# Edge phase of the message-passing kernel: ordering the ScalarE and VectorE readers of the output-projection PSUM banks and the PE's reuse of those banks

A Trainium2 kernel in raw Bass, reviewed for correctness before it was run.

## The reference

~~~python
import numpy as np
import jax
import jax.numpy as jnp
def _softmax(x, axis=-1):
    return jax.nn.softmax(x, axis=axis)
def _gelu(x):
    return jax.nn.gelu(x, approximate=True)
def _silu(x):
    return jax.nn.silu(x)
def _sigmoid(x):
    return jax.nn.sigmoid(x)
def _layernorm(x, axis=-1, eps=1e-05):
    m = jnp.mean(x, axis=axis, keepdims=True)
    v = jnp.var(x, axis=axis, keepdims=True)
    return (x - m) / jnp.sqrt(v + eps)
def _scatter_add(tgt, idx, src, axis=0):
    return tgt.at[idx].add(src)
def _segment_sum(src, seg, n):
    return jax.ops.segment_sum(src, seg, n)
kernel_name = 'mk_gnn_resnorm_d1_gnn_r32_07449a'
def setup_inputs(seed: int=0):
    np.random.seed(seed)
    _w = jnp.asarray
    def _rec_inputs():
        import jax
        import jax.numpy as jnp
        _gk = jax.random.key(seed)
        x = -0.0003713 + 1 * jax.random.normal(jax.random.fold_in(_gk, 1), (3125, 128), jnp.float32)
        src = jax.random.randint(jax.random.fold_in(_gk, 2), (50000,), 0, 3125, jnp.int32)
        dst = jnp.minimum((3125 * jax.random.uniform(jax.random.fold_in(_gk, 3), (50000,)) ** 2.0).astype(jnp.int32), 99999)
        _o = jnp.argsort(dst, stable=True)
        src = src[_o]
        dst = dst[_o]
        edge_attr_4 = 0.000669165 + 0.999965 * jax.random.normal(jax.random.fold_in(_gk, 11), (50000, 4), jnp.float32)
        return (x, src, dst, edge_attr_4)
    x, src, dst, edge_attr_4 = _rec_inputs()
    def _L0_gnn_setup():
        import jax, jax.numpy as jnp
        import numpy as np
        N_NODES = 3125
        N_EDGES = 18750
        D = 128
        H = 256
        RAW = 4
        STEPS = 4
        EPS = 1e-05
        def _swish(v):
            return v * jax.nn.sigmoid(v)
        def _layernorm(v, g, b):
            m = jnp.mean(v, axis=-1, keepdims=True)
            var = jnp.var(v, axis=-1, keepdims=True)
            return (v - m) * jax.lax.rsqrt(var + EPS) * g + b
        key = jax.random.key(seed)
        ks = jax.random.split(key, 16)
        def w(k, shape, fan_in):
            return jax.random.normal(k, shape, dtype=jnp.float32) / np.sqrt(fan_in)
        x = jax.random.normal(ks[0], (N_NODES, D), dtype=jnp.float32)
        edge_index = jax.random.randint(ks[1], (2, N_EDGES), 0, N_NODES, dtype=jnp.int32)
        edge_attr_raw = jax.random.normal(ks[2], (N_EDGES, RAW), dtype=jnp.float32)
        return {'x': x, 'edge_index': edge_index, 'edge_attr_raw': edge_attr_raw, 'enc_W': w(ks[3], (RAW, D), RAW), 'enc_b': jnp.zeros((D,), jnp.float32), 'eW1': w(ks[4], (3 * D, H), 3 * D), 'eb1': jnp.zeros((H,), jnp.float32), 'eW2': w(ks[5], (H, D), H), 'eb2': jnp.zeros((D,), jnp.float32), 'eg': jnp.ones((D,), jnp.float32), 'ebeta': jnp.zeros((D,), jnp.float32), 'nW1': w(ks[6], (2 * D, H), 2 * D), 'nb1': jnp.zeros((H,), jnp.float32), 'nW2': w(ks[7], (H, D), H), 'nb2': jnp.zeros((D,), jnp.float32), 'ng': jnp.ones((D,), jnp.float32), 'nbeta': jnp.zeros((D,), jnp.float32)}
    _L0_gnn_all = _L0_gnn_setup()
    _L0_gnn_in = {k: v for k, v in _L0_gnn_all.items() if k in ('enc_W', 'enc_b', 'eW1', 'eb1', 'eW2', 'eb2', 'eg', 'ebeta', 'nW1', 'nb1', 'nW2', 'nb2', 'ng', 'nbeta')}
    del _L0_gnn_all
    return {'x': x, 'src': src, 'dst': dst, 'edge_attr_4': edge_attr_4, 'L0_gnn_enc_W': _L0_gnn_in['enc_W'], 'L0_gnn_enc_b': _L0_gnn_in['enc_b'], 'L0_gnn_eW1': _L0_gnn_in['eW1'], 'L0_gnn_eb1': _L0_gnn_in['eb1'], 'L0_gnn_eW2': _L0_gnn_in['eW2'], 'L0_gnn_eb2': _L0_gnn_in['eb2'], 'L0_gnn_eg': _L0_gnn_in['eg'], 'L0_gnn_ebeta': _L0_gnn_in['ebeta'], 'L0_gnn_nW1': _L0_gnn_in['nW1'], 'L0_gnn_nb1': _L0_gnn_in['nb1'], 'L0_gnn_nW2': _L0_gnn_in['nW2'], 'L0_gnn_nb2': _L0_gnn_in['nb2'], 'L0_gnn_ng': _L0_gnn_in['ng'], 'L0_gnn_nbeta': _L0_gnn_in['nbeta']}
def reference(x, src, dst, edge_attr_4, L0_gnn_enc_W, L0_gnn_enc_b, L0_gnn_eW1, L0_gnn_eb1, L0_gnn_eW2, L0_gnn_eb2, L0_gnn_eg, L0_gnn_ebeta, L0_gnn_nW1, L0_gnn_nb1, L0_gnn_nW2, L0_gnn_nb2, L0_gnn_ng, L0_gnn_nbeta):
    import jax
    import jax.numpy as jnp
    def _L0_gnn_ref(x, edge_index, edge_attr_raw, enc_W, enc_b, eW1, eb1, eW2, eb2, eg, ebeta, nW1, nb1, nW2, nb2, ng, nbeta):
        import jax, jax.numpy as jnp
        import numpy as np
        N_NODES = 3125
        N_EDGES = 18750
        D = 128
        H = 256
        RAW = 4
        STEPS = 4
        EPS = 1e-05
        def _swish(v):
            return v * jax.nn.sigmoid(v)
        def _layernorm(v, g, b):
            m = jnp.mean(v, axis=-1, keepdims=True)
            var = jnp.var(v, axis=-1, keepdims=True)
            return (v - m) * jax.lax.rsqrt(var + EPS) * g + b
        src = edge_index[0]
        dst = edge_index[1]
        edge_attr = _swish(edge_attr_raw @ enc_W + enc_b)
        for _ in range(STEPS):
            e_in = jnp.concatenate([edge_attr, x[src], x[dst]], axis=-1)
            e_upd = _layernorm(_swish(e_in @ eW1 + eb1) @ eW2 + eb2, eg, ebeta)
            edge_attr = edge_attr + e_upd
            agg = jax.ops.segment_sum(edge_attr, dst, num_segments=N_NODES)
            n_in = jnp.concatenate([x, agg], axis=-1)
            x = x + _layernorm(_swish(n_in @ nW1 + nb1) @ nW2 + nb2, ng, nbeta)
        return x
    edge_index = jnp.stack([src, dst])
    x = _layernorm(x + _L0_gnn_ref(x, edge_index, edge_attr_4, L0_gnn_enc_W, L0_gnn_enc_b, L0_gnn_eW1, L0_gnn_eb1, L0_gnn_eW2, L0_gnn_eb2, L0_gnn_eg, L0_gnn_ebeta, L0_gnn_nW1, L0_gnn_nb1, L0_gnn_nW2, L0_gnn_nb2, L0_gnn_ng, L0_gnn_nbeta), axis=-1)
    return x
_drawn_inputs = setup_inputs
def setup_inputs(seed=0):
    import zlib
    import numpy as np
    out = dict(_drawn_inputs(seed))
    spreads = {'L0_gnn_enc_b': (0.0, 0.1),
     'L0_gnn_eb1': (0.0, 0.1),
     'L0_gnn_eb2': (0.0, 0.1),
     'L0_gnn_eg': (1.0, 0.2),
     'L0_gnn_ebeta': (0.0, 0.1),
     'L0_gnn_nb1': (0.0, 0.738),
     'L0_gnn_nb2': (0.0, 0.487),
     'L0_gnn_ng': (1.0, 0.2),
     'L0_gnn_nbeta': (0.0, 0.1)}
    factors = {}
    for name, (base, spread) in spreads.items():
        noise = np.random.default_rng([zlib.crc32(name.encode()), seed]).standard_normal(out[name].shape)
        drawn = base * np.exp(spread * noise) if base else spread * noise
        out[name] = jnp.asarray(drawn.astype(out[name].dtype))
    for name, factor in factors.items():
        out[name] = (out[name] * factor).astype(out[name].dtype)
    return out
~~~

## The kernel before

This version failed with a data race:

~~~text
PsumBankConflict: PSUM bank conflict (core 0): DVE READ(psum) and the earlier Activation READ(psum) both use PSUM bank 4, partitions 0-31, and nothing orders them: the earlier instruction is Activation instruction #537 and engine DVE is only synchronized with Activation instructions through #533. Two engines may not access one 2048-byte PSUM bank within the same 32-partition quadrant at the same time, reads included and whether or not their bytes overlap (here partitions 0-127 on Activation and 0-127 on DVE): the bank is one single-ported RAM per partition and the hardware does not arbitrate. On trn2 the NEFF runs to completion and NRT reports TRAINIUM_NC_ERROR_TYPE_PSUM_COLLISION (NRT_EXEC_COMPLETED_WITH_ERR, code 1004), a colliding read can return corrupted data and a colliding Activation or DVE write is mostly dropped; measured for every pairing of a PE write, an Activation read or write and a DVE read or write in one block, clean across quadrants and across banks. Order the two with a semaphore wait, or put them on different banks. (neuron-cc's scheduler fences such pairs, in a pass concourse does not run; Tile serializes the accesses to each PSUM bank.)
Prior Instruction I-21491 : ACT Activation out=[dt.float32@arena_set+14720:[[26160, 128], [1, 128]], dt.float32@arena_set+22531:[[26160, 128], [1, 1]]] in=[dt.float32@psum_set+2432:[[4096, 128], [1, 128]], 0, 1, 0] func=ActivationFunctionType.Square  update:S[edge_sq]++1
[cut]
~~~

Parts that the change does not touch are left out, as marked.

~~~python
from contextlib import ExitStack
import concourse.bass as bass
from concourse import mybir
F32, F16, F8, I32 = mybir.dt.float32, mybir.dt.float16, mybir.dt.float8e4, mybir.dt.int32
ALU = mybir.AluOpType
ACT = mybir.ActivationFunctionType
AX = mybir.AxisListType
ds = bass.ds
P = 128
N, E = 3125, 50000
D, H, RAW, STEPS, EPS = 128, 256, 4, 4, 1e-5
TPG = 4
GE = TPG * P
G1 = -(-E // GE)
NT = -(-N // P)
NPAD = NT * P
G2 = (E + NT * (GE - 1)) // GE
G2 += G2 % 2
LAST = E - (G1 - 1) * GE
CH = 5
NCH = NT // CH
CW = CH * P
EP, EC = 125, 400
R = 4
R8 = 8
LAG = 4
HALF_N = P // 2
HALF_E = GE // 2
SORT = 15616
SCRATCH = SORT + GE * 12
ARENA = SCRATCH + 4400
RSQRT_SEED = float(0x5F3759DF)
NEWTON = 3
NEWTON_OPS = 2 + 3 * NEWTON
def build_program(nc, x_in, src_in, dst_in, attr_in, enc_W, enc_b, eW1, eb1, eW2, eb2, eg, ebeta,
                  nW1, nb1, nW2, nb2, ng, nbeta, out):
    ctx = ExitStack()
    with ctx:
        def sb(name, shape, dt):
            return ctx.enter_context(nc.sbuf_tensor(name, shape, dt))
        def sem(name):
            return ctx.enter_context(nc.semaphore(name))
        def dram(name, shape, dt):
            return nc.dram_tensor(name, shape, dt, kind="Internal").ap()
# ... lines 45 to 105 left out
        e_new = [take(GE) for _ in range(R)]
        sq = [take(GE) for _ in range(2)]
        rows = [take(TPG * H, F16).rearrange("p (t c) -> p t c", t=TPG) for _ in range(R)]
        q_win = [take(H, F16) for _ in range(R)]
# ... lines 110 to 180 left out
        psum = ctx.enter_context(nc.psum_tensor("psum", [P, 8, 512], F32))
# ... lines 182 to 194 left out
        SU = Sems("setup")
        GS = Sems("general")
        Z = Sems("init")
        ES = Sems("edge")
        ND = Sems("node")
# ... lines 200 to 269 left out
        NW = 16 * (15 + 2 * TPG)
# ... lines 271 to 519 left out
        class Groups:
            U = R
            def __init__(self, S, lo, hi):
                self.S, self.lo, self.hi = S, lo, hi
            def loop(self, eng, body, back, ahead):
                U = self.U
# ... lines 526 to 541 left out
        class Init(Groups):
            def group(self, ap, i, off):
                return ap[ds(R * i + off, 1), :, :].rearrange("a p c -> (a p) c")
            def sp(self, sp):
                S = self.S
# ... lines 547 to 578 left out
            def pe(self, pe):
                S = self.S
# ... lines 581 to 619 left out
            def act(self, act):
                S = self.S
# ... lines 622 to 664 left out
            def pool(self, pool):
                S = self.S
# ... lines 667 to 678 left out
            def dve(self, dve):
                S = self.S
# ... lines 681 to 712 left out
                        dve.wait_ge(S("deg"), c(i, off - 1))
                    dve.wait_ge(S("degm"), c(i, off))
                    dve.tensor_tensor(degree[:, ds(w, P)], degree[:, ds(w, P)], psum[:, 4 + off % 2, 0:P], ALU.add).then_inc(S("deg"), 1)
                def low_attributes(i, off):
                    if not self.has(i, off):
                        return
                    if self.has(i, off - 2):
                        dve.wait_ge(S("encm"), c(i, off - 2))
                    dve.wait_ge(S("atc"), c(i, off))
                    dve.tensor_tensor(at16[off % 2][64:64 + TPG * RAW + 1, :], psum[0:TPG * RAW + 1, off % 2, 0:P],
                                       at16[off % 2][0:TPG * RAW + 1, :], ALU.subtract).then_inc(S("atlo"), 1)
                if self.lo == 0:
                    for k in range(R):
                        dve.memset(at_in[k][:, TPG * RAW:TPG * RAW + 1], 1.0).then_inc(S("one"), 1)
                    for k in range(2):
                        dve.memset(at16[k][0:96, :], 0.0).then_inc(S("one"), 1)
                    dve.wait_ge(S("one"), R + 2)
                rel(0, self.lo)
                low_attributes(0, self.lo)
                def body(i):
                    for j in range(R):
                        if self.runs(i, j):
                            rel(i, j + 1)
                            low_attributes(i, j + 1)
                        matrices_of(i, j)
                        w = window(i, j - 2)
                        add_counts(i, j - 2, w)
                self.loop(dve, body, back=4, ahead=1)
        I1, I2 = Init(Z, 0, G1), Init(Z, G1, G2)
        class Edge(Groups):
            U = R8
            def __init__(self, S, lo, hi, wide):
                super().__init__(S, lo, hi)
                self.wide = wide
            def last_step(self, s):
                return isinstance(s, int) and s == STEPS - 1
            def ring(self, s, i, off, r=R):
                return s * len(range(off % r, G2, r)) + i * (self.U // r) + off // r + 1
            def gathered(self, s, g):
                j = g % R
                n = sum(x % R == j for x in range(self.lo, self.hi))
                before = sum(x % R == j for x in range(self.lo))
                return 16 * TPG * (s * n + g // R + 1 - before)
            def gathered_dyn(self, s, i, off):
                return self.rows_sem(off), self.gathered(s, off % R) + 16 * TPG * (i * (self.U // R) + off // R)
            def rows_sem(self, off):
                return self.S(f"rows{off % R}" if self.lo == 0 else f"extra_rows{off % R}")
            def newton_base(self, s, i, off):
                return (s * (G2 // 2) + i * (self.U // 2) + off // 2) * NEWTON_OPS
            def skip_per_group(self, eng, *names):
                for x in names:
                    eng.sem_inc(self.S(x), G2 - G1)
            def skip_ring(self, eng, name, per_group, r=R):
                for j in range(r):
                    n = sum(g % r == j for g in range(G1, G2))
                    eng.sem_inc(self.S(f"{name}{j}"), per_group * n)
            def skip_sp(self, sp):
                self.skip_ring(sp, "st", 16, R8)
                self.skip_ring(sp, "q", 48)
                self.skip_ring(sp, "oh", 16)
                self.skip_ring(sp, "out", 16)
            def skip_pe(self, pe):
                self.skip_per_group(pe, "transposed", "src", "h", "v", "sum")
            def skip_act(self, act):
                self.skip_per_group(act, "h32", "hh", "eT", "sq", "eh")
            def skip_dve(self, dve):
                self.skip_per_group(dve, "hl", "gu", "scaled", "new", "el", "added")
                dve.sem_inc(self.S("newton"), NEWTON_OPS * (G2 - G1) // 2)
            def sp(self, sp, s):
                S, U = self.S, self.U
                c = lambda i, off: s * G2 + U * i + off + 1
                def group(ap, i, off):
                    return ap[ds(U * i + off, 1), :, :].rearrange("a p c -> (a p) c")
                def load(i, off):
                    if not self.has(i, off):
                        return
                    k, k8 = off % R, off % R8
                    if self.has(i, off - R8):
                        sp.wait_ge(S("new"), c(i, off - R8))
                        sp.wait_ge(S("transposed"), c(i, off - R8))
                        fence(sp)
                    sp.dma_start(st_in[k8].rearrange("p t c -> p (t c)"), group(state, i, off)).then_inc(S(f"st{k8}"), 16)
                    if self.has(i, off - R):
                        sp.wait_ge(S("h"), c(i, off - R))
                        fence(sp)
                    if self.wide:
                        w = sp.value_load(win[0:1, ds(U * i + off, 1)], min_val=0, max_val=N - P)
                        for part in range(2):
                            sp.dma_start(q_win[k][:, part * H:(part + 1) * H],
                                         q_table[ds(w, P), part * H:(part + 1) * H]).then_inc(S(f"q{k}"), 16)
                    else:
                        for h in range(2):
                            w = sp.value_load(half_win[0:1, h, ds(U * i + off, 1)], min_val=0, max_val=2 * (N - HALF_N))
                            sp.dma_start(q_win[k][:, h * H:(h + 1) * H],
                                         q_table.rearrange("n (s e) -> (n s) e", s=2)[ds(w, P), :]).then_inc(S(f"q{k}"), 16)
                    sp.dma_start(oht[k].bitcast(F32), group(matrices, i, off)[:, GE // 4:GE // 2]).then_inc(S(f"q{k}"), 16)
                def load_sum(i, off):
                    if not self.has(i, off):
                        return
                    k = off % R
                    if self.has(i, off - R):
                        sp.wait_ge(S("sum"), c(i, off - R))
                        fence(sp)
                    sp.dma_start(oh[k].bitcast(F32), group(matrices, i, off)[:, 0:GE // 4]).then_inc(S(f"oh{k}"), 16)
                def store(i, off):
                    if not self.has(i, off) or self.last_step(s):
                        return
                    k = off % R
                    sp.wait_ge(S("el"), c(i, off))
                    fence(sp)
                    sp.dma_start(group(state, i, off), st_out[k].rearrange("p t c -> p (t c)")).then_inc(S(f"out{k}"), 16)
                for g in range(self.lo, self.lo + 3):
                    load(0, g)
                def body(i):
                    for j in range(U):
                        if self.runs(i, j):
                            load(i, j + 3)
                        load_sum(i, j - LAG)
                        store(i, j - LAG - 2)
                self.loop(sp, body, back=LAG + 2, ahead=3)
                if not self.last_step(s):
                    for j in range(R):
                        g = max(x for x in range(self.lo, self.hi) if x % R == j)
                        sp.wait_ge(S(f"out{j}"), 16 * self.ring(s, 0, g))
                        fence(sp)
                sp.wait_ge(S("added"), c(0, self.hi - 1))
                fence(sp)
            def pool(self, pool, s):
                S = self.S
                def gather(g):
                    k = g % R
                    if g - R >= self.lo:
                        pool.wait_ge(S("src"), s * G2 + g - R + 1)
                    for t in range(TPG):
                        pool.indirect_dma_start(
                            out=rows[k][:, t, :], out_offset=None, in_=p_table,
                            in_offset=bass.IndirectOffsetOnAxis(ap=idx_all[:, g, t:t + 1], axis=0),
                        ).then_inc(self.rows_sem(g), 16)
                for g in range(self.lo, self.hi):
                    gather(g)
            def pe(self, pe, s):
                S, U = self.S, self.U
                c = lambda i, off: s * G2 + U * i + off + 1
                def turn(i, off):
                    if not self.has(i, off):
                        return
                    k8 = off % R8
                    pe.wait_ge(S(f"st{k8}"), 16 * self.ring(s, i, off, R8))
                    if self.has(i, off - 1):
                        pe.wait_ge(S("eT"), c(i, off - 1))
                    for p in range(2):
                        for t in range(TPG):
                            n = p * TPG + t
                            x = pe.transpose(ps_t[:, n * P:(n + 1) * P], st_in[k8][:, t, p * D:(p + 1) * D], ident16[:, :])
                    x.then_inc(S("transposed"), 1)
                def hidden(i, off):
                    if not self.has(i, off):
                        return
                    k, k2 = off % R, off % 2
                    pe.wait_ge(S(f"q{k}"), 48 * self.ring(s, i, off))
                    if self.has(i, off - 2):
                        pe.wait_ge(S("hh"), c(i, off - 2))
                    fence(pe)
                    if self.wide:
                        for half in range(2):
                            for p in range(2):
                                pe.matmul(ps_h(k2)[:, half, :], q_win[k][:, p * H + half * D:p * H + half * D + D], oht[k],
                                          start=p == 0, stop=False, skip_group_check=True)
                    else:
                        for half in range(2):
                            for h in range(2):
                                pe.matmul(ps_h(k2)[:, half, :].rearrange("q (t p) -> q t p", t=TPG)[:, :, h * HALF_N:(h + 1) * HALF_N],
                                          q_win[k][:, h * H + half * D:h * H + half * D + D],
                                          oht[k].rearrange("q (t p) -> q t p", t=TPG)[:, :, h * HALF_N:(h + 1) * HALF_N],
                                          start=True, stop=False, skip_group_check=True)
                    pe.wait_ge(*self.gathered_dyn(s, i, off))
                    for t in range(TPG):
                        for half in range(2):
                            for p in range(2):
                                x = pe.matmul(ps_h(k2)[:, half, t * P:(t + 1) * P],
                                              rows[k][:, t, p * H + half * D:p * H + half * D + D], ident16[:, :],
                                              start=False, stop=False, skip_group_check=True)
                    x.then_inc(S("src"), 1)
                    pe.wait_ge(S("eT"), c(i, off))
                    for half in range(2):
                        cols = slice(half * D, (half + 1) * D)
                        for w, p in ((w1_hi, 0), (w1_hi, 1), (w1_lo, 0)):
                            x = pe.matmul(ps_h(k2)[:, half, :], w[:, cols], eT[k2][:, p, :],
                                          start=False, stop=w is w1_lo, skip_group_check=True)
                    x.then_inc(S("h"), 1)
                def output(i, off):
                    if not self.has(i, off):
                        return
                    k2 = off % 2
                    if self.has(i, off - 2):
                        pe.wait_ge(S("sq"), c(i, off - 2))
                        pe.wait_ge(S("gu"), c(i, off - 2))
                    pe.matmul(ps_v(k2), ones16[:, :], v_bias[:, :], start=True, stop=False, skip_group_check=True)
                    pe.wait_ge(S("hl"), c(i, off))
                    for t in range(TPG):
                        for half in range(2):
                            for h, w in ((hh, w2_hi), (hh, w2_lo), (hl, w2_hi)):
                                x = pe.matmul(ps_v(k2)[:, t * P:(t + 1) * P], h[k2][:, half, t * P:(t + 1) * P], w[:, half, :],
                                              start=False, stop=half == 1 and h is hl, skip_group_check=True)
                    x.then_inc(S("v"), 1)
                def node_sums(i, off):
                    if not self.has(i, off):
                        return
                    k = off % R
                    pe.wait_ge(S("el"), c(i, off))
                    if self.has(i, off - 1):
                        pe.wait_ge(S("added"), c(i, off - 1))
                    pe.wait_ge(S(f"oh{k}"), 16 * self.ring(s, i, off))
                    fence(pe)
                    for t in range(TPG):
                        for p in range(2):
                            x = pe.matmul(ps_a[:, 0:P], st_out[k][:, t, p * D:(p + 1) * D], oh[k][:, t * P:(t + 1) * P],
                                          start=t == 0 and p == 0, stop=t == TPG - 1 and p == 1, skip_group_check=True)
                    x.then_inc(S("sum"), 1)
                turn(0, self.lo)
                turn(0, self.lo + 1)
                def body(i):
                    for j in range(U):
                        hidden(i, j)
                        if self.runs(i, j):
                            turn(i, j + 2)
                        output(i, j - 1)
                        node_sums(i, j - LAG - 3)
                self.loop(pe, body, back=LAG + 3, ahead=2)
            def act(self, act, s):
                S, U = self.S, self.U
                c = lambda i, off: s * G2 + U * i + off + 1
                def silu(i, off):
                    if not self.has(i, off):
                        return
                    k2 = off % 2
                    act.wait_ge(S("h"), c(i, off))
                    if self.has(i, off - 2):
                        act.wait_ge(S("hl"), c(i, off - 2))
                    act.activation(h32[k2], ps_h(k2), ACT.Silu).then_inc(S("h32"), 1)
                    if self.has(i, off - 2):
                        act.wait_ge(S("v"), c(i, off - 2))
                    act.activation(hh[k2], ps_h(k2), ACT.Silu).then_inc(S("hh"), 1)
                def squares(i, off):
                    if not self.has(i, off):
                        return
                    k2, pair = off % 2, off // 2 % 2
                    act.wait_ge(S("v"), c(i, off))
                    if self.has(i, off - 2):
                        act.wait_ge(S("sq"), c(i, off - 2))
                    if off % 2 == 0 and self.has(i, off - 4):
                        act.wait_ge(S("newton"), self.newton_base(s, i, off - 4) + NEWTON_OPS)
                    for t in range(TPG):
                        n = TPG * k2 + t
                        x = act.activation(sq[k2][:, t * P:(t + 1) * P], ps_v(k2)[:, t * P:(t + 1) * P], ACT.Square,
                                           accum_out=nv[pair][:, n:n + 1])
                    x.then_inc(S("sq"), 1)
                def turned(i, off):
                    if not self.has(i, off):
                        return
                    k2 = off % 2
                    act.wait_ge(S("transposed"), c(i, off))
                    if self.has(i, off - 2):
                        act.wait_ge(S("h"), c(i, off - 2))
                    act.copy(eT[k2].rearrange("p k e -> p (k e)"), ps_t[:, :]).then_inc(S("eT"), 1)
                def high(i, off):
                    if not self.has(i, off):
                        return
                    k = off % R
                    act.wait_ge(S("new"), c(i, off))
                    if self.has(i, off - R):
                        act.wait_ge(S("sum"), c(i, off - R))
                        if not self.last_step(s):
                            act.wait_ge(S(f"out{k}"), 16 * self.ring(s, i, off - R))
                    act.copy(st_out[k][:, :, 0:D], e_new[k].rearrange("p (t f) -> p t f", t=TPG)).then_inc(S("eh"), 1)
                turned(0, self.lo)
                turned(0, self.lo + 1)
                def body(i):
                    for j in range(U):
                        silu(i, j)
                        squares(i, j - 1)
                        if self.runs(i, j):
                            turned(i, j + 2)
                        high(i, j - LAG - 1)
                self.loop(act, body, back=LAG + 1, ahead=2)
            def dve(self, dve, s):
                S, U = self.S, self.U
                c = lambda i, off: s * G2 + U * i + off + 1
                def low(i, off):
                    if not self.has(i, off):
                        return
                    k2 = off % 2
                    dve.wait_ge(S("hh"), c(i, off))
                    dve.wait_ge(S("h32"), c(i, off))
                    if self.has(i, off - 2):
                        dve.wait_ge(S("v"), c(i, off - 2))
                    dve.tensor_tensor(hl[k2], h32[k2], hh[k2], ALU.subtract).then_inc(S("hl"), 1)
                def gains(i, off):
                    if not self.has(i, off):
                        return
                    k, k2 = off % R, off % 2
                    dve.wait_ge(S("v"), c(i, off))
                    if self.has(i, off - R):
                        dve.wait_ge(S("scaled"), c(i, off - R))
                    dve.tensor_tensor(gu[k].rearrange("p (t f) -> p t f", t=TPG), ps_v(k2).rearrange("p (t f) -> p t f", t=TPG),
                                      g_row[:, :].unsqueeze(1).to_broadcast([P, TPG, D]), ALU.mult).then_inc(S("gu"), 1)
                def root(i, off, a, b):
                    off = off // 2 * 2
                    if not self.has(i, off):
                        return
                    pair = off // 2 % 2
                    if a == 0:
                        dve.wait_ge(S("sq"), c(i, off + 1))
                        if self.has(i, off - 4):
                            dve.wait_ge(S("scaled"), c(i, off - 3))
                    newton(dve, nv[pair], rs[pair], nt[pair], S("newton"), self.newton_base(s, i, off), a, b)
                def scale(i, off, t):
                    if not self.has(i, off):
                        return
                    k, k8, pair, n = off % R, off % R8, off // 2 % 2, TPG * (off % 2) + t
                    if t == 0:
                        dve.wait_ge(S("newton"), self.newton_base(s, i, off) + NEWTON_OPS)
                        dve.wait_ge(S("gu"), c(i, off))
                        dve.wait_ge(S(f"st{k8}"), 16 * self.ring(s, i, off, R8))
                        if self.has(i, off - R):
                            dve.wait_ge(S("el"), c(i, off - R))
                    x = dve.scalar_tensor_tensor(e_new[k][:, t * P:(t + 1) * P], gu[k][:, t * P:(t + 1) * P],
                                                 rs[pair][:, n:n + 1], st_in[k8][:, t, D:2 * D], ALU.mult, ALU.add)
                    if t == TPG - 1:
                        x.then_inc(S("scaled"), 1)
                def add_old(i, off):
                    if not self.has(i, off):
                        return
                    k, k8 = off % R, off % R8
                    dve.wait_ge(S("scaled"), c(i, off))
                    e3 = e_new[k].rearrange("p (t f) -> p t f", t=TPG)
                    dve.tensor_tensor(e3, e3, st_in[k8][:, :, 0:D], ALU.add).then_inc(S("new"), 1)
                def low_new(i, off):
                    if not self.has(i, off):
                        return
                    k = off % R
                    dve.wait_ge(S("eh"), c(i, off))
                    dve.tensor_tensor(st_out[k][:, :, D:2 * D], e_new[k].rearrange("p (t f) -> p t f", t=TPG),
                                      st_out[k][:, :, 0:D], ALU.subtract).then_inc(S("el"), 1)
                def window(i, off):
                    if self.has(i, off):
                        return dve.value_load(win[0:1, ds(U * i + off, 1)], min_val=0, max_val=N - P)
                def add_window(i, off, w):
                    if not self.has(i, off):
                        return
                    if self.has(i, off - 1):
                        dve.wait_ge(S("added"), c(i, off - 1))
                    dve.wait_ge(S("sum"), c(i, off))
                    dve.tensor_tensor(agg[:, ds(w, P)], agg[:, ds(w, P)], ps_a[:, 0:P], ALU.add).then_inc(S("added"), 1)
                def body(i):
                    for j in range(U):
                        w = window(i, j - LAG - 4)
                        low(i, j)
                        if j % 2:
                            root(i, j - 3, 0, 1)
                            add_window(i, j - LAG - 4, w)
                            root(i, j - 3, 1, 2)
                            gains(i, j - 1)
                            for t in range(TPG):
                                root(i, j - 3, t + 2, t + 3)
                                scale(i, j - LAG, t)
                            root(i, j - 3, 6, 7)
                            low_new(i, j - LAG - 2)
                            root(i, j - 3, 7, 8)
                            add_old(i, j - LAG)
                            root(i, j - 3, 8, 9)
                        else:
                            root(i, j - 4, 9, 10)
                            add_window(i, j - LAG - 4, w)
                            gains(i, j - 1)
                            root(i, j - 4, 10, NEWTON_OPS)
                            low_new(i, j - LAG - 2)
                            for t in range(TPG):
                                scale(i, j - LAG, t)
                            add_old(i, j - LAG)
                self.loop(dve, body, back=LAG + 4, ahead=0)
        S1, S1w, S2 = Edge(ES, 0, G1, False), Edge(ES, 0, G1, True), Edge(ES, G1, G2, True)
        HALF = CW // 2
        QUARTERS = [(half, m) for half in range(2) for m in range(2)]
        def ps_n(c, j):
            return psum[:, j % 2, 0:HALF]
        def ps_u(t):
            return psum[:, 4 + t // 4, (t % 4) * P:(t % 4) * P + P]
        def ps_p(t):
            return psum[:, (2, 6, 7)[t % 3], :]
        class Node:
            def __init__(self, S, update, tables, final):
                self.S, self.update, self.tables, self.final = S, update, tables, final
            def counts(self, s, c):
                a = s * NCH + c
                return a, a + (NCH if self.update else 0)
            def schedule(self, hidden, output, tables):
                hidden(0)
                for c in range(NCH):
                    if c + 1 < NCH:
                        hidden(c + 1)
                    output(c, lambda: tables(c - 1) if c else None)
                tables(NCH - 1)
            def sp(self, sp, s):
                S = self.S
                if self.tables:
                    for c in range(NCH):
                        _, b = self.counts(s, c)
                        for t in range(CH):
                            sp.wait_ge(S("plo"), CH * b + t + 1)
                            fence(sp)
                            for k, table in ((0, p_table), (1, q_table)):
                                sp.dma_start(table[c * CW + t * P:c * CW + (t + 1) * P, :].rearrange("n (s e) -> n s e", s=2),
                                             pq[t][:, :, k, :]).then_inc(S(f"tab{t}"), 16)
                    for t in range(CH):
                        sp.wait_ge(S(f"tab{t}"), 32 * (self.counts(s, 0)[1] + NCH))
                        fence(sp)
                if self.final:
                    for c in range(NCH):
                        sp.wait_ge(S("fin"), c + 1)
                        whole = min((c + 1) * CH, N // P) - c * CH
                        sp.dma_start(out[c * CW:c * CW + whole * P, :].rearrange("(t p) f -> p t f", p=P),
                                     xf[c % 2][:, 0:whole, :]).then_inc(S(f"xst{c % 2}"), 16)
                        if whole < CH:
                            sp.dma_start(out[N // P * P:N, :], xf[c % 2][0:N % P, whole, :]).then_inc(S("xlast"), 16)
                    sp.wait_ge(S("xst0"), 48)
                    sp.wait_ge(S("xst1"), 32)
                    sp.wait_ge(S("xlast"), 16)
            def pe(self, pe, s):
                S = self.S
                def hidden(c):
                    if not self.update:
                        return
                    a, _ = self.counts(s, c)
                    for j, (half, m) in enumerate(QUARTERS):
                        if 4 * c + j >= 2:
                            pe.wait_ge(S("act1"), 4 * a + j - 1)
                        cols = slice(c * CW + half * HALF, c * CW + (half + 1) * HALF)
                        for k, rhs in enumerate((xT_all, agg)):
                            x = pe.matmul(ps_n(c, j), nw1[:, k, m * P:(m + 1) * P], rhs[:, cols], start=k == 0, stop=k == 1)
                        x.then_inc(S("hid"), 1)
                def output(c, after):
                    if not self.update:
                        return after()
                    a, _ = self.counts(s, c)
                    if c:
                        pe.wait_ge(S("scaled"), a)
                    for t in range(CH):
                        pe.wait_ge(S("act1"), 4 * a + (2 if t < 2 else 4))
                        pe.matmul(ps_u(t), ones16[:, :], u_bias[:, :], start=True, stop=False, skip_group_check=True)
                        for k in range(2):
                            x = pe.matmul(ps_u(t), hN[c % 2][:, k, t * P:(t + 1) * P], nw2[:, k, :], start=False, stop=k == 1,
                                          skip_group_check=True)
                        x.then_inc(S("u"), 1)
                    after()
                def tables(c):
                    if not self.tables:
                        return
                    a, b = self.counts(s, c)
                    if self.update:
                        pe.wait_ge(S("xn"), a + 1)
                    for t in range(CH):
                        if t == CH - 1:
                            pe.wait_ge(S("xT"), 2 * b + 1)
                        elif t == 0 and c:
                            pe.wait_ge(S("xT"), 2 * b)
                        x = pe.transpose(psum[:, 3, (t % 4) * P:(t % 4 + 1) * P], x_all[:, c * CH + t, :], ident32[:, :])
                        if t >= CH - 2:
                            x.then_inc(S("xTp"), 1)
                    for t in range(CH):
                        pe.wait_ge(S("xT"), 2 * b + 1 + (t == CH - 1))
                        if t >= 3:
                            pe.wait_ge(S("plo"), CH * b + t - 2)
                        elif t < 2 and c:
                            pe.wait_ge(S("plo"), CH * b + t - 1)
                        cols = slice(c * CW + t * P, c * CW + (t + 1) * P)
                        pe.matmul(ps_p(t), xT_all[:, cols], w_pq[:, :, :].rearrange("p k h -> p (k h)"),
                                  start=True, stop=False, skip_group_check=True)
                        pe.matmul(ps_p(t)[:, 0:H], ones16[:, :], p_bias[:, :], start=False, stop=True,
                                  skip_group_check=True).then_inc(S("pq"), 1)
                self.schedule(hidden, output, tables)
            def act(self, act, s):
                S = self.S
                def hidden(c):
                    if not self.update:
                        return
                    a, _ = self.counts(s, c)
                    if c >= 2:
                        act.wait_ge(S("u"), CH * (a - 1))
                    for j, (half, m) in enumerate(QUARTERS):
                        act.wait_ge(S("hid"), 4 * a + j + 1)
                        act.activation(hN[c % 2][:, m, half * HALF:(half + 1) * HALF], ps_n(c, j), ACT.Silu,
                                       bias=nb1_col[:, m:m + 1]).then_inc(S("act1"), 1)
                def output(c, after):
                    if not self.update:
                        return after()
                    a, _ = self.counts(s, c)
# ... lines 1210 to 1232 left out
            def dve(self, dve, s):
                S = self.S
# ... lines 1235 to 1380 left out
_INS = ['x', 'src', 'dst', 'edge_attr_4', 'L0_gnn_enc_W', 'L0_gnn_enc_b', 'L0_gnn_eW1', 'L0_gnn_eb1',
        'L0_gnn_eW2', 'L0_gnn_eb2', 'L0_gnn_eg', 'L0_gnn_ebeta', 'L0_gnn_nW1', 'L0_gnn_nb1', 'L0_gnn_nW2',
        'L0_gnn_nb2', 'L0_gnn_ng', 'L0_gnn_nbeta']
def kernel(**inputs):
# ... lines 1385 to 1390 left out
    for name in _INS:
        a = _np.ascontiguousarray(inputs[name])
        arrays[f"in_{name}"] = a
        args.append(nc.dram_tensor(f"in_{name}", a.shape, _mybir.dt.from_np(a.dtype), kind="ExternalInput").ap())
    args.append(nc.dram_tensor("out_0", (N, D), _mybir.dt.float32, kind="ExternalOutput").ap())
# ... lines 1396 to 1399 left out
~~~

## The change

The change keeps ScalarE's sum-of-squares pass and VectorE's gain multiply from reading the same `ps_v` bank at the same time. `gains` now waits for `sq` of its own group instead of `v`, so the two readers run one after the other. Because `gu` now implies `sq`, the PE needs only the `gu` wait before it refills the bank two groups later.

~~~diff
--- before.py
+++ after.py
@@ -904,9 +904,8 @@
                     if not self.has(i, off):
                         return
                     k2 = off % 2
                     if self.has(i, off - 2):
-                        pe.wait_ge(S("sq"), c(i, off - 2))
                         pe.wait_ge(S("gu"), c(i, off - 2))
                     pe.matmul(ps_v(k2), ones16[:, :], v_bias[:, :], start=True, stop=False, skip_group_check=True)
                     pe.wait_ge(S("hl"), c(i, off))
                     for t in range(TPG):
@@ -1010,9 +1009,9 @@
                 def gains(i, off):
                     if not self.has(i, off):
                         return
                     k, k2 = off % R, off % 2
-                    dve.wait_ge(S("v"), c(i, off))
+                    dve.wait_ge(S("sq"), c(i, off))
                     if self.has(i, off - R):
                         dve.wait_ge(S("scaled"), c(i, off - R))
                     dve.tensor_tensor(gu[k].rearrange("p (t f) -> p t f", t=TPG), ps_v(k2).rearrange("p (t f) -> p t f", t=TPG),
                                       g_row[:, :].unsqueeze(1).to_broadcast([P, TPG, D]), ALU.mult).then_inc(S("gu"), 1)
~~~

## The check

The check is the build for the chip, then a run in the instruction-level simulator with its race detector on. The run must end, and the outputs must be finite and agree with the reference within bounds. The ways it can end:

A. it passes
B. a data race: two accesses to the same memory (SBUF, PSUM or DRAM) that nothing orders, a PSUM bank conflict among them
C. a semaphore race: a wait that different increments can meet, or an increment or clear that is not ordered with a wait and can change what the wait sees
D. deadlock or hang: instructions wait on each other for ever, whether the build finds the cycle, the simulator stops, or the run times out
E. NaN or inf turns up in an output or on the way
F. wrong values: finite, but they differ from the reference by more than the check allows
G. a read of memory that was never written or still holds another tile's data, or an access out of bounds
H. the build refuses the kernel: no space, an operand or instruction that the hardware rules do not allow, or a check of the builder such as low-precision accumulation
I. the chip stops the program with an error

## The review, before the run

**The changed ordering**

- `ps_v(k2)` is written by PE `output`, then read by ACT `squares` and DVE `gains`. `squares` increments `sq` on its fourth tile. ACT completes in order, so `sq >= c(i, off)` covers all four reads, and the reported ACT/DVE pair is ordered.
- The PE refill waits for `gu` of `off - 2`. That follows `sq` of `off - 2`, which follows `v`. The dropped `sq` wait is therefore implied, provided the detector carries order transitively. Its "synchronized through #533" wording suggests it does.
- Counts are unchanged. `sq` and `gu` each get one increment per group, `c` is `s * G2 + U * i + off + 1`, and the skip paths add `G2 - G1` to both.

**Deadlock**

- In trip j, DVE waits for `sq` of j-1. ACT issues `squares(j-1)` just after `silu(j)`, and DVE `low(j)` already waits for the `hh` of that `silu`.
- `squares(j-1)` also needs `v` of j-1. PE needs `hl` of j-1 (DVE trip j-1) and `gu` of j-3 (DVE trip j-2). Both are earlier.
- For even j-1 it needs all 11 Newton steps of pair j-5. `root` runs steps 0–8 in trip j-2 and steps 9–10 in trip j-1. Both precede trip j, so there is no cycle.
- First trip: `gains(0)` needs `squares(0)`, which has no Newton or `sq` predecessor. It is safe.

**Other edge banks**

- `ps_h`: PE waits `hh` of `off - 2`, and only ACT reads it. Safe.
- `ps_t`: PE waits `eT` of `off - 1`, and only ACT reads it. Safe.
- `ps_a`: PE waits `added` of `off - 1`, and only DVE reads it. Safe.
- `nv[pair]`: `squares` waits for Newton of the pair two back, and `root` waits `sq` of `off + 1`. Safe.
- `gu[k]`: four slots, guarded by `scaled` of `off - R`. Safe.

**Accumulation inside `hidden`: least trusted**

The wide branch opens each bank once with `start=p == 0`, over all 512 columns. The narrow branch issues two matmuls into the same bank `ps_h(k2)[:, half, :]`, for h = 0 and h = 1, both with `start=True, stop=False`. They cover columns 0–63 and 64–127 of each of the four 128-column tiles.

The Trainium skill's PSUM page says a starting matmul clears the written-bits of the whole 2 KiB bank on the quadrants it touches. It clears the bits and leaves the data. A later non-starting matmul overwrites wherever the bit is clear.

- After h = 0: 256 columns hold the target-node term, bits set.
- After h = 1: the other 256 columns are set, and the first 256 bits are cleared again.
- Next come the `rows[k]` matmuls with `start=False` on `t * P:(t + 1) * P`. With p = 0, columns 64–127 accumulate, but columns 0–63 are overwritten.

The `x[dst]` contribution then vanishes for 256 of the 512 edges in every narrow group. Everything stays finite, and `skip_group_check=True` silences the group check. No semaphore matters here. `start=h == 0` would be right, because h = 1 would find clear bits and overwrite.

The test inputs probably take this branch. The sparsest nodes have about 8 edges each, so 256 sorted edges span about 32 nodes and fit a 64-node half window. The selection code between `S1` and `S1w` is not shown. The earlier run stopped at a race, so it shows nothing about output values.

**Unseen parts**

The node phase packs `ps_u(0..3)` into bank 4 and increments `u` per tile. If its hidden ACT and DVE code reads that bank while PE fills it, or reads it from both engines at once, a second bank conflict would appear before any output comparison. The node PE code's handling of bank 3 suggests care with shared banks.

**Numerics**

The fp16 high/low splits and three Newton steps look adequate. Operand shapes match in the visible code.

Chances: A 0.34, B 0.11, C 0.01, D 0.03, E 0.02, F 0.46, G 0.01, H 0.01, I 0.01.

Forecast: F

## The result

The version gave wrong values.

~~~text
output 0 (3125, 128): relative error 4.616e-01 (under 2e-2 is asked for); farthest at (2153, 100): -0.7895439863204956 for 3.3505561351776123
~~~

## The repair

A later version passed the same check. Against the failing version:

~~~diff
--- before.py
+++ after.py
@@ -878,19 +878,19 @@
                             for p in range(2):
                                 pe.matmul(ps_h(k2)[:, half, :], q_win[k][:, p * H + half * D:p * H + half * D + D], oht[k],
                                           start=p == 0, stop=False, skip_group_check=True)
                     else:
                         for half in range(2):
                             for h in range(2):
                                 pe.matmul(ps_h(k2)[:, half, :].rearrange("q (t p) -> q t p", t=TPG)[:, :, h * HALF_N:(h + 1) * HALF_N],
                                           q_win[k][:, h * H + half * D:h * H + half * D + D],
                                           oht[k].rearrange("q (t p) -> q t p", t=TPG)[:, :, h * HALF_N:(h + 1) * HALF_N],
-                                          start=True, stop=False, skip_group_check=True)
+                                          start=h == 0, stop=False, skip_group_check=True)
                     pe.wait_ge(*self.gathered_dyn(s, i, off))
                     for t in range(TPG):
                         for half in range(2):
                             for p in range(2):
                                 x = pe.matmul(ps_h(k2)[:, half, t * P:(t + 1) * P],
                                               rows[k][:, t, p * H + half * D:p * H + half * D + D], ident16[:, :],
                                               start=False, stop=False, skip_group_check=True)
                     x.then_inc(S("src"), 1)
                     pe.wait_ge(S("eT"), c(i, off))
~~~

## Why

**Cause.** In the narrow branch of `Edge.pe.hidden`, each `half` sends two matmuls into the same `ps_h(k2)[:, half, :]`, for h = 0 and h = 1, and both carry `start=True, stop=False`. The output is 128 partitions by 512 fp32 columns. That is one 2 KiB bank on all four quadrants, provided the view starts on a bank boundary. The definition of `ps_h` is among the lines left out.

The rearranged slice `[:, :, h * HALF_N:(h + 1) * HALF_N]` gives h = 0 columns 0–63 of each of the four 128-column tiles, and h = 1 columns 64–127. The two writes share no column. The Trainium skill's page "PSUM — Partial Sum Buffer" says a starting matmul nevertheless clears the written-bits of the whole bank on the quadrants it writes, leaves the data in place, and that a strided output sets bits only on the columns it addresses.

**Order of events in one half:**

1. h = 0 clears the bank's bits and writes 256 columns, whose bits are then set.
2. h = 1 clears the bits again, the 256 of step 1 included, and sets the bits of its own 256 columns.
3. The `rows[k]` matmuls follow with `start=False`. With p = 0, columns 64–127 of each tile accumulate. Columns 0–63 have clear bits, so they are overwritten and their bits set. With p = 1 all columns accumulate.
4. The `eT` matmuls add to what is left.

So 256 of 512 columns lose the `q_win` term, apparently the destination-node part of the edge input. The other terms remain, nothing divides by the lost value, and a layer norm follows. The result is finite but wrong, and the tool reports a relative error of 4.616e-01 against 2e-2. `skip_group_check=True` on these matmuls apparently lets the overlap pass without complaint.

**Repair.** The one changed line is `start=h == 0`. Now only h = 0 clears the bank. Then h = 1 finds clear bits in its columns, overwrites there and sets them. All 512 bits are set before the `rows[k]` matmuls, so these accumulate everywhere. PE executes the matmuls in program order, so no semaphore is needed. This cures the fault: the arithmetic itself changes, and the same check passes. As the edit lies only in the `else` branch, the failing and the passing run together also show that the test inputs reach that branch.

**What has nothing to do with it.** The reviewed change, `gains` waiting for `sq` and the PE dropping its own `sq` wait, is untouched by the repair and stands in the passing version. It ended the reported bank conflict. The matmul flags are the same in the version that stopped on the race, so the fault was there already, hidden because that check ended earlier.

**Not settled.** What chooses between the narrow `S1` and the wide `S1w` is in lines left out, so the share of affected edges and the exact size of 4.616e-01 cannot be derived. Why element (2153, 100) is the farthest cannot be derived either.

## On a chip

Yes, by the Trainium skill's page "PSUM — Partial Sum Buffer": on trn2 a second starting matmul in the same bank and quadrants clears the first one's bits, and the next non-starting matmul overwrites its partial sum, with wrong numbers and no error raised. The chip itself was not run here.

## The review in hindsight

The forecast was right in both letter and place. The deciding step was to look past the changed waits at the flags in `hidden`, and to set the two branches side by side. The wide branch has `start=p == 0`, while the narrow one has `start=True` for both values of h in one bank. The review then followed the bits column by column: "With p = 0, columns 64–127 accumulate, but columns 0–63 are overwritten." It also named the edit `start=h == 0`, which is the repair.

It was equally right that the changed waits are sound. The conflict did not come back, and the repair leaves those lines alone. The remark that the earlier run "stopped at a race, so it shows nothing about output values" kept that run from being taken as evidence for the flags.

Its remaining doubt was whether the inputs reach the narrow branch. The selection code is left out, and the estimate of about 32 nodes per 256 edges was a reasonable substitute. The suspected conflict in the node phase did not appear.

## What to carry to other kernels

Where several matmuls fill disjoint columns of one PSUM bank and the matmuls that accumulate onto them are issued only after all of these, only the first one issued in that bank and quadrant may carry the start flag. Disjoint columns do not protect the earlier partial sum, because a start clears the written-bits of the whole bank on the quadrants it writes. When a version stops on a race, its output values have not been checked, so read the accumulation flags in both arms of a branch even if the next change touches only waits.
